# A change to a kernel

A Trainium2 kernel in Tile. Each change is traced through the code before it is run; then its result is given, and at the end why.

## The inputs

From the reference program:

~~~python
kernel_name = 'mk_conv_attn_hybrid_d2_conv_nchw128_5bd47a'
~~~

The reference program's inputs, by name, type and shape:

~~~text
x: float32 [16, 128, 64, 64]
L0_conv_W_in: float32 [128, 512]
L0_conv_conv_w: float32 [256, 4]
L0_conv_conv_b: float32 [256]
L0_conv_W_xproj: float32 [256, 40]
L0_conv_W_dt: float32 [8, 256]
L0_conv_b_dt: float32 [256]
L0_conv_A_log: float32 [256, 16]
L0_conv_D_param: float32 [256]
L0_conv_W_out: float32 [256, 128]
L1_attn_W_kv: float32 [2048, 128]
L1_attn_q_proj: float32 [8, 128]
L1_ffn_gate_w: float32 [64, 128]
L1_ffn_gate_b: float32 [64]
L1_ffn_weight1: float32 [64, 129, 512]
L1_ffn_weight2: float32 [64, 513, 128]
~~~

## The kernel

This version passes the check below. Parts that the changes do not touch are left out, as marked.

~~~python
from contextlib import ExitStack
import concourse.bass as bass
import concourse.tile as tile
from concourse import mybir
from concourse.masks import make_identity
from concourse._compat import with_exitstack
F32 = mybir.dt.float32
BF16 = mybir.dt.bfloat16
AF = mybir.ActivationFunctionType
ALU = mybir.AluOpType
PSUM = bass.MemoryType.PSUM
DRAM = bass.MemoryType.DRAM
P = 128
L = 512
NEG = -3.0e38
# ... lines 16 to 23 left out
def bc(ap, shape):
    return ap.to_broadcast(list(shape))
@with_exitstack
def conv_attn_hybrid(ctx: ExitStack, tc: tile.TileContext, x, w_in, conv_w, conv_b, w_xproj, w_dt, b_dt,
                     a_log, d_param, w_out, w_kv, q_proj, gate_w, gate_b, weight1, weight2, out):
    nc = tc.nc
    NB, C, HH, WW = x.shape
    T = HH * WW
    NBLK = T // L
    CB = L // P
    NCH = T // P
    DI = w_in.shape[1] // 2
    NH2 = DI // P
    R, N = w_dt.shape[0], a_log.shape[1]
    NX = R + 2 * N
    KC = conv_w.shape[1]
    HD = q_proj.shape[0]
    E = gate_w.shape[0]
# ... lines 42 to 45 left out
    assert C == P and O == P and NH2 == 2 and T % L == 0 and 2 * E == P and NB % 2 == 0 and NB <= 32
    x_f = x.rearrange("b c h w -> b c (h w)")
    out_f = out.rearrange("b c h w -> b c (h w)")
    dram = ctx.enter_context(tc.tile_pool(name="dram", bufs=1, space=DRAM))
# ... lines 50 to 52 left out
    o_d = dram.tile([NB, E, O], F32, name="o_d")
    const = ctx.enter_context(tc.tile_pool(name="const", bufs=1))
    ident = const.tile([P, P], F32, name="ident")
    make_identity(nc, ident)
    ones = const.tile([P, P], F32, name="ones")
    nc.gpsimd.memset(ones, 1.0)
    mean_w = const.tile([P, P], F32, name="mean_w")
    nc.gpsimd.memset(mean_w, 1.0 / C)
    eps = const.tile([P, 1], F32, name="eps")
    nc.gpsimd.memset(eps, 1e-5)
# ... lines 63 to 69 stand in the diff
        cmat = wp.tile([P, P], F32, name="cmat")
        nc.vector.tensor_tensor(cmat, ident, mean_w, ALU.subtract)
        identb = [wp.tile([P, P], BF16, name=f"identb{u}") for u in range(2)]
        nc.vector.tensor_copy(identb[0], ident)
        for u in range(2):
            nc.vector.tensor_copy(identb[1][:, bass.ts(u, 64)], ident[:, bass.ts(1 - u, 64)])
        minusb = wp.tile([P, P], BF16, name="minusb")
        nc.vector.tensor_scalar(minusb, ident, -1.0, None, ALU.mult)
        ident_hd = wp.tile([P, P], F32, name="ident_hd")
        nc.vector.tensor_scalar(ident_hd, ident, float(HD), None, ALU.mult)
# ... lines 80 to 89 left out
        wx = wp.tile([P, NH2, NX], F32, name="wx")
        wdt = wp.tile([R, DI], F32, name="wdt")
        wo = wp.tile([P, NH2, C], F32, name="wo")
        a_neg = wp.tile([P, NH2, N], F32, name="a_neg")
        cb = wp.tile([P, NH2], F32, name="cb")
        bdt = wp.tile([P, NH2], F32, name="bdt")
        dpar = wp.tile([P, NH2], F32, name="dpar")
        wk = wp.tile([P, HD, P], F32, name="wk")
        wv = wp.tile([P, HD, P], F32, name="wv")
        q1 = wp.tile([P, 4, 2, CB, 32], F32, name="q1")
        e1 = wp.tile([P, CB * 4, 2, 32], F32, name="e1")
        lh = wp.tile([P, L], BF16, name="lh")
        rh = wp.tile([P, 4, L], BF16, name="rh")
# ... lines 103 to 108 stand in the diff
        nc.vector.memset(negc, NEG)
        nc.vector.memset(q1, 0.0)
        nc.vector.memset(e1, 0.0)
        nc.vector.memset(carry, 0.0)
        nc.vector.memset(lh, 0.0)
        for u in range(2):
            rows = slice(64 * u, 64 * u + 64)
            nc.vector.tensor_reduce(negc[rows, :], ident[rows, 64 * u + 12 : 64 * u + 15], mybir.AxisListType.X, ALU.add)
        nc.vector.tensor_scalar(lh, lh, negc, None, ALU.subtract)
        nc.vector.memset(rh, 0.0)
        for x in range(4):
            for u in range(2):
                rows = slice(64 * u, 64 * u + 64)
                nc.vector.tensor_reduce(negc[rows, :], ident[rows, 64 * u + 3 * x : 64 * u + 3 * x + 3],
                                        mybir.AxisListType.X, ALU.add)
            nc.vector.tensor_scalar(rh[:, x, :], rh[:, x, :], negc, None, ALU.subtract)
        for c in range(CB):
            nc.vector.tensor_reduce(negc, ident.rearrange("p (j r) -> p r j", r=32)[:, c : c + 6 : 5, :],
                                    mybir.AxisListType.XY, ALU.add)
            nc.vector.tensor_scalar(off[:, c : c + 1], negc, 1.0, -OFF, ALU.subtract, ALU.mult)
        nc.vector.memset(negc, NEG)
        nc.sync.dma_start(wz, w_in[:, DI:])
        nc.sync.dma_start(wx, w_xproj.rearrange("(a p) j -> p a j", p=P))
        nc.sync.dma_start(wdt, w_dt)
        nc.sync.dma_start(wo, w_out.rearrange("(a p) j -> p a j", p=P))
        nc.sync.dma_start(a_neg, a_log.rearrange("(a p) n -> p a n", p=P))
        with nc.allow_non_contiguous_dma(reason="three small vectors"):
            nc.sync.dma_start(cb, conv_b.rearrange("(a p) -> p a", p=P))
            nc.sync.dma_start(bdt, b_dt.rearrange("(a p) -> p a", p=P))
            nc.sync.dma_start(dpar, d_param.rearrange("(a p) -> p a", p=P))
        nc.scalar.activation(a_neg, a_neg, AF.Exp)
        nc.vector.tensor_scalar(a_neg, a_neg, -1.0, None, ALU.mult)
        with tc.tile_pool(name="prep", bufs=1) as prep:
# ... lines 142 to 146 left out
            mask_ps = ps.tile([P, L], F32, tag="ps", name="mask_ps")
# ... lines 148 to 153 left out
            for k in range(KC):
                nc.vector.tensor_tensor(wc[:, k, :], wxs, cw[:, :, k], ALU.mult)
            qn = prep.tile([HD, P], F32, name="qn")
            nc.sync.dma_start(qn, q_proj)
            qt_ps = ps.tile([P, L], F32, tag="ps", name="qt_ps")
            nc.tensor.transpose(qt_ps[:, :HD], qn, ident[:HD, :HD])
            for g in range(2):
                for c in range(CB):
                    nc.vector.tensor_copy(q1[:, :, g, c, 5 * g + c], qt_ps[:, 4 * g : 4 * g + 4])
            kvn = prep.tile([P, HD, 2, C], F32, name="kvn")
            nc.sync.dma_start(kvn, w_kv.rearrange("(h d two) c -> d h two c", h=HD, two=2))
            for j, dst in ((0, wk), (1, wv)):
                for g in range(HD // 4):
                    tp = ps.tile([P, 4, P], F32, tag="ps", name="kvt_ps")
                    for h in range(4):
                        nc.tensor.transpose(tp[:, h, :], kvn[:, 4 * g + h, j, :], ident)
                    nc.vector.tensor_copy(dst[:, bass.ts(g, 4), :], tp)
        xp = st.enter_context(tc.tile_pool(name="xp", bufs=1))
        xsp = st.enter_context(tc.tile_pool(name="xsp", bufs=2))
# ... lines 173 to 179 stand in the diff
        vp_ = st.enter_context(tc.tile_pool(name="vp", bufs=2))
        a1 = st.enter_context(tc.tile_pool(name="a1", bufs=1))
        stp = st.enter_context(tc.tile_pool(name="stp", bufs=2))
        bcd = st.enter_context(tc.tile_pool(name="bcd", bufs=3, space=DRAM))
        NK = NB * NBLK
        blocks, gn, res, att = {}, {}, {}, {}
        def load_exp():
            tc.keep_in_program_order(nc.scalar.preload_act_table_set(EXP_LN))
        def softplus(out_, in_, bias):
            ACT.activation(out_, in_, AF.Softplus, bias=bias)
        def bank(name):
            return ps.tile([P, L], F32, tag="ps", name=name)
        def short(name):
            return tmp.tile([P, L], F32, tag="tmp", name=name)
        def gn_load(b, i):
            if i == 0:
                gn[b] = dict(stats=stp.tile([P, NBLK, 6], F32, tag="stats", name="stats"))
            t = short("xs")
            SP.dma_start(t, x_f[b, :, bass.ts(i, L)])
            gn[b]["t"] = t
        def gn_stats(b, i):
            DVE.bn_stats(gn[b]["stats"][:, i, :], gn[b]["t"])
        def gn_end(b, part):
            w = gn[b]
            if part == 0:
                w["mv"] = stp.tile([P, 2], F32, tag="mv", name="mv")
                w["gs"] = stp.tile([P, 5], F32, tag="gs", name="gs")
                DVE.bn_aggr(w["mv"], w["stats"].rearrange("p a b -> p (a b)"))
            mv, gs = w["mv"], w["gs"]
            if part == 1:
                w["gp"] = bank("gn_ps")
                PE.matmul(w["gp"][:, 0:1], gmat, mv[:, 0:1], start=True, stop=True)
                ACT.copy(gs[:, 0:1], w["gp"][:, 0:1])
            if part == 2:
                DVE.tensor_tensor(gs[:, 1:2], mv[:, 0:1], gs[:, 0:1], ALU.subtract)
                DVE.scalar_tensor_tensor(gs[:, 1:2], gs[:, 1:2], gs[:, 1:2], mv[:, 1:2], ALU.mult, ALU.add)
            if part == 3:
                w["gp"] = bank("gn_ps2")
                PE.matmul(w["gp"][:, 0:1], gmat, gs[:, 1:2], start=True, stop=True)
                ACT.activation(gs[:, 2:3], w["gp"][:, 0:1], AF.Ln, bias=eps)
                ACT.activation(gs[:, 3:4], gs[:, 2:3], AF.Exp, scale=-0.5)
            if part == 4:
                DVE.tensor_scalar(gs[:, 4:5], gs[:, 0:1], gs[:, 3:4], -1.0, ALU.mult, ALU.mult)
# ... lines 223 to 233 left out
        def norm_block(k):
            w = blocks[k]
            t, gs = w["xb"], gn[w["b"]]["gs"]
            t = t[:, KC - 1 :] if w["i"] == 0 else t
            ACT.activation(t, t, AF.Identity, bias=gs[:, 4:5], scale=gs[:, 3:4])
        def conv(k, a):
            w = blocks[k]
            pt = w[f"xs{a}"] = bank("xs_ps")
            for t in range(KC):
                PE.matmul(pt, wc[:, t, bass.ts(a, P)], w["xb"][:, t : t + L], start=(t == 0), stop=(t == KC - 1))
        def conv_silu(k):
            w = blocks[k]
            xc = w["xc"] = mp.tile([P, NH2, L], F32, tag="xc", name="xc")
            for a in range(NH2):
# ... lines 248 to 254 stand in the diff
                ACT.activation(z[:, a, :], pt, AF.Silu)
        def xproj(k):
            w = blocks[k]
            pt = bank("dbl_ps")
            for a in range(NH2):
                PE.matmul(pt[:NX, :], wx[:, a, :], w["xc"][:, a, :], start=(a == 0), stop=(a == NH2 - 1))
            dbl = w["dbl"] = m1.tile([NX, L], F32, tag="dbl", name="dbl")
            ACT.copy(dbl, pt[:NX, :])
        def store_bc(k):
            w = blocks[k]
            w["bcs"] = bcd.tile([2 * N, L], F32, tag="bcs", name="bcs")
# ... lines 266 to 276 stand in the diff
            DVE.tensor_tensor(du, w["delta"], w["xc"], ALU.mult)
        def skip(k):
            xc = blocks[k]["xc"]
            for a in range(NH2):
                ACT.activation(xc[:, a, :], xc[:, a, :], AF.Copy, scale=dpar[:, a : a + 1])
        def load_bc(k, n):
            w = blocks[k]
            t = w["bc", n] = bcp.tile([P, 2, L], F32, tag="bc", name="bct")
            SP.dma_start(t, w["bcs"][n : n + N + 1 : N, :].partition_broadcast(P))
        def decay(k, n):
            w = blocks[k]
            da = w["da", n] = dap.tile([P, NH2, L], F32, tag="da", name="da")
            for a in range(NH2):
                ACT.activation(da[:, a, :], w["delta"][:, a, :], AF.Exp, scale=a_neg[:, a, n : n + 1])
        def product(k, n):
            w = blocks[k]
            bx = w["bx"] = bps.tile([P, NH2, L], F32, tag="bx", name="bx")
            DVE.tensor_tensor(bx, w["du"], bc(w["bc", n][:, 0:1, :], [P, NH2, L]), ALU.mult)
        def scan(k, n, between):
            w = blocks[k]
            b, i = w["b"], w["i"]
            if n == 0 and i == 0:
                gn[b]["state"] = stp.tile([P, N, NH2], F32, tag="state", name="state")
            bt, da, bx = w.pop(("bc", n)), w["da", n], w.pop("bx")
            h = w["h", n] = hp_.tile([P, NH2, L], F32, tag="h", name="h")
            for a in range(NH2):
                if a:
                    between(n)
                DVE.tensor_tensor_scan(h[:, a, :], da[:, a, :], bx[:, a, :],
                                       0.0 if i == 0 else gn[b]["state"][:, n, a : a + 1], ALU.mult, ALU.add)
            POOL.tensor_tensor(da, h, bc(bt[:, 1:2, :], [P, NH2, L]), ALU.mult)
        def add_pair(k, n):
            w = blocks[k]
            POOL.dma_start(w["da", n], w.pop(("da", n - 1)), accum_op=ALU.add)
        def keep_state(k, n):
            w = blocks[k]
            h = w.pop(("h", n))
            if w["i"] < NBLK - 1:
                POOL.tensor_copy(gn[w["b"]]["state"][:, n, :], h[:, :, L - 1])
        def add_y(k, n):
# ... lines 317 to 322 left out
            for c in range(L // P):
                for a in range(NH2):
                    PE.matmul(w["y"][:, c, bass.ts(a, P)], src[:, a, bass.ts(c, P)], ident,
# ... lines 326 to 332 left out
        def turn_y(k):
            w = blocks[k]
            for a in range(NH2):
                yb = w[f"yb{a}"] = bank("yb_ps")
                for c in range(L // P):
                    PE.transpose(yb[:, bass.ts(c, P)], w["yt"][:, c, bass.ts(a, P)], ident)
        def gate(k):
            w = blocks[k]
            for a in range(NH2):
                DVE.tensor_tensor(w["z"][:, a, :], w[f"yb{a}"], w["z"][:, a, :], ALU.mult)
# ... lines 343 to 345 left out
        def out_proj(k):
            w = blocks[k]
            w["o"] = bank("o_ps")
            for a in range(NH2):
                PE.matmul(w["o"], wo[:, a, :], w["z"][:, a, :], start=(a == 0), stop=False)
            PE.matmul(w["o"].rearrange("p (j i) -> p j i", j=L // HH), ident, tokens_of(w), start=False, stop=True)
        def load_residual(b, part):
            if part == 0:
                res[b] = xp.tile([P, T], F32, tag="xt", name="xt")
            SP.dma_start(res[b][:, bass.ts(part, T // 4)], x_f[b, :, bass.ts(part, T // 4)])
        def store_residual(b, part):
            SP.dma_start(t1_d[b, :, bass.ts(part, T // 4)], res[b][:, bass.ts(part, T // 4)])
        def put_back(k):
            w = blocks.pop(k)
            ACT.copy(tokens_of(w), w["o"].rearrange("p (j i) -> p j i", j=L // HH))
        def load_x(m, first=False):
# ... lines 362 to 367 left out
            SP.dma_start(s["x"], t1_d[b, :, bass.ts(i, L)])
        def ln_center(m):
            s = att[m]
            s["cen"] = bank("cen_ps")
            PE.matmul(s["cen"], cmat, s.pop("x"), start=True, stop=True)
        def ln_square(m):
            s = att[m]
            s["sq"] = short("sq")
            ACT.activation(s["sq"], s["cen"], AF.Square)
        def ln_var(m):
            s = att[m]
            s["var"] = bank("var_ps")
            PE.matmul(s["var"], mean_w, s.pop("sq"), start=True, stop=True)
        def ln_scale(m):
            s = att[m]
            s["rstd"] = short("rstd")
            ACT.activation(s["rstd"], s.pop("var"), AF.Ln, bias=eps)
            ACT.activation(s["rstd"], s["rstd"], AF.Exp, scale=-0.5)
        def ln_apply(m):
            s = att[m]
            s["xn"] = a1.tile([P, L], F32, tag="xn", name="xn", bufs=2)
            DVE.tensor_tensor(s["xn"], s.pop("cen"), s.pop("rstd"), ALU.mult)
        def key(m, h):
            s = att[m]
            kp = bank("k_ps")
            PE.matmul(kp, wk[:, h, :], s["xn"], start=True, stop=True)
            s["kt", h] = short("kt")
            ACT.activation(s["kt", h], kp, AF.Silu)
# ... lines 396 to 406 stand in the diff
            last = stp.tile([P, 32], F32, tag=f"last_{what}", name=f"last_{what}")
            DVE.transpose(last, local[:, P - 32 :])
            z = zs[what][m % 2]
# ... lines 410 to 416 stand in the diff
                                       last[:, 5 * g : 5 * g + 4], z[:, 5 * g : 5 * g + 1], op0, op1)
            back = stp.tile([P, 32], F32, tag=f"back_{what}", name=f"back_{what}")
            DVE.transpose(back, z)
            return back[:, 31:32]
# ... lines 421 to 433 stand in the diff
            ACT.activation(s["w"], s["x2"][:, 0, :], AF.Exp, scale=-1.0)
# ... lines 435 to 441 stand in the diff
            et = bank("et_ps")
            PE.transpose(et[:, :P], s.pop("w"), ident)
            src = et[:, :P].rearrange("p (j r) -> p r j", r=32)
            dst = e1.rearrange("p (c j) g q -> p c j g q", j=4)
            for g in range(2):
                ACT.copy(dst[:, :, :, g, 5 * g : 5 * g + 4],
                         bc(src[:, 5 * g : 5 * g + 4, :].unsqueeze(3), [P, CB, 4, CB]))
        def score_log(m):
            s = att[m]
            x = s["x2"]
            ACT.activation(x[:, 1, :], s.pop("sum"), AF.Ln, bias=s.pop("before"))
            s["parts"] = a1.tile([P, 3, 2, P], BF16, tag="parts", name="parts")
            ACT.copy(s["parts"][:, 0], x)
        def inverse(m):
            s = att[m]
            s["e"] = a1.tile([P, CB, P], F32, tag="e", name="e", bufs=2)
            for c in range(CB):
                ACT.activation(s["e"][:, c, :], s["x2"][:, 1, :], AF.Exp, bias=off[:, c : c + 1], scale=-1.0)
# ... lines 460 to 466 stand in the diff
        def split(m, part):
            s = att[m]
            ACT.copy(s["parts"][:, part], s["rest"][:, : 2 * P].rearrange("p (w s) -> p w s", s=P))
        def store_parts(m):
            s = att[m]
            s["pd"] = bcd.tile([P, 3, 2, P], BF16, tag="pd", name="pd")
            ACT.dma_start(s["pd"], s.pop("parts"))
        def spread_parts(m):
            s = att[m]
            pd = s.pop("pd").rearrange("p t w s -> t w p s")
# ... lines 477 to 483 left out
        def value(m, c, g):
            s = att[m]
            if g == 0:
                s["v", c] = vp_.tile([P, HD, P], F32, tag="v", name="v")
            hs = bass.ts(g, 4)
            vp = ps.tile([P, 4, P], F32, tag="ps", name="v_ps")
            PE.matmul(vp.rearrange("p h d -> p (h d)"), s["xn"][:, bass.ts(c, P)],
                      wv[:, hs, :].rearrange("p h d -> p (h d)"), start=True, stop=True)
            ACT.activation(s["v", c][:, hs, :], vp, AF.Silu)
        def weights(m, c):
            s = att[m]
            wm = s["wm", c] = a1.tile([P, 2, 2, 2, P], F32, tag="wm", name="wm", bufs=2)
            rp = [bank("w_ps") for _ in range(2)]
            for u in range(2):
                rows = slice(64 * u, 64 * u + 64)
                PE.matmul(rp[u], lh[rows, bass.ts(c, P)], rh[rows, :, bass.ts(c, P)], start=True, stop=True)
            for u in range(2):
                for x in range(2):
                    at, to = slice(64 * (u ^ x), 64 * (u ^ x) + 64), slice(64 * x, 64 * x + 64)
                    n = 64 * x + 64
                    PE.matmul(rp[u].rearrange("p (h t) -> p h t", t=P)[to, :, :n], identb[u][at, to],
                              bc(maskb[u][at, :n].unsqueeze(1), [64, 4, n]), start=False, stop=True, skip_group_check=True)
            for u in range(2):
                ACT.activation(wm[:, u].rearrange("p q g t -> p (q g t)"), rp[u], AF.Exp)
# ... lines 508 to 514 stand in the diff
                PE.matmul(s["o"][:, cols], v[:, h, :], wm[:, j // 2, j % 2, g, :], start=(c % 2 == 0 and h == 0),
                          stop=(h == HD - 1), skip_group_check=True)
            cp = s["cp", c] = bank("carry_ps")
            first = m % NBLK == 0 and c == 0
            for g in range(2):
                for j in range(4):
                    PE.matmul(cp[32 * j : 32 * j + 32, :P], e1[:, 4 * c + j, g, :], v[:, 4 * g + j, :],
                              start=(g == 0), stop=(g == 1))
            if not first:
                PE.matmul(cp[:, :P], ident, carry[:, (c - 1) % 4, :], start=False, stop=True, skip_group_check=True)
        def carry_on(m, c):
            ACT.copy(carry[:, c, :], att[m].pop(("cp", c))[:, :P])
        def attend_before(m, c):
            s = att[m]
            if m % NBLK or c:
                PE.matmul(s["o"][:, bass.ts(c % 2, P)], carry[:, (c - 1) % 4, :], s["e"][:, c, :], start=False,
                          stop=True, skip_group_check=True)
        def add_x(m, half):
            s = att[m]
            PE.matmul(s["o"][:, : L // 2], ident_hd, s["x"][:, bass.ts(half, L // 2)], start=False, stop=True,
                      skip_group_check=True)
        def finish(m, half):
            b, i = divmod(m, NBLK)
            s = att[m] if half == 0 else att.pop(m)
            xs = s["x"][:, bass.ts(half, L // 2)]
# ... lines 540 to 546 stand in the diff
            nonlocal made
            for _ in range(count):
                if made < len(order) and made <= k * N + n + lead and order[made][0] in blocks \
                        and "delta" in blocks[order[made][0]]:
                    decay(*order[made])
                    made += 1
        for i in range(NBLK):
            gn_load(0, i)
            gn_stats(0, i)
        for i in range(2):
# ... lines 557 to 561 left out
        load_exp()
# ... lines 563 to 565 left out
        conv(0, 0)
        conv(0, 1)
        conv_silu(0)
        xproj(0)
        store_bc(0)
        delta(0)
        delta_x(0)
        load_exp()
        for n in range(LEAD_BC):
            load_bc(0, n)
        decays(0, 0, 6)
        for k in range(NK + LAG + 1):
            b, i = divmod(k, NBLK)
            cur = k if k < NK else None
            prev = k - 1 if 0 <= k - 1 < NK else None
            nxt = k + 1 if k + 1 < NK else None
            m = k - LAG if LAG <= k < NK + LAG else None
            mp_ = k - LAG - 1 if k > LAG else None
            mn = k - LAG + 1 if 0 <= k - LAG + 1 < NK else None
# ... lines 585 to 587 left out
            def between(n):
# ... lines 589 to 595 left out
                if n == 15 and nxt is not None:
                    delta_x(nxt)
            def beside(n):
                if n == 0:
                    if mp_ is not None:
                        attend_before(mp_, 1)
                        add_x(mp_, 0)
                    if m is not None:
                        key(m, 0), key(m, 1), key(m, 2)
                    if mp_ is not None:
                        finish(mp_, 0)
                    if prev is not None:
                        add_y(prev, N - 3)
                if n == 1:
# ... lines 610 to 612 left out
                    if prev is not None:
                        add_y(prev, N - 2)
                        add_y(prev, N - 1)
                    if nxt is not None:
                        norm_block(nxt)
                    if cur is not None:
                        skip(cur)
                    if prev is not None:
                        take_y(prev)
                if n == 2:
                    if m is not None:
                        key(m, 5), key(m, 6), key(m, 7)
                    if prev is not None:
                        turn_y(prev)
                    if cur is not None:
                        add_y(cur, -1)
                if n == 3:
                    if m is not None:
                        score(m, 1)
                    if prev is not None:
                        gate(prev)
                    if mp_ is not None:
                        for x in range(4, 8):
                            value(mp_, x // 2, x % 2)
                if n == 4:
                    load_exp()
                    if m is not None:
# ... lines 640 to 708 stand in the diff
                        load_block(k + 2, ACT)
# ... lines 710 to 752 stand in the diff
                        load_bc(*order[later])
                    scan(cur, n, between)
                    keep_state(cur, n)
                    if n % 2 and n < N - 2:
                        add_pair(cur, n)
                else:
# ... lines 759 to 771 stand in the diff
                if n == 13 and k + 2 < NK:
                    no_tokens(k + 2)
                if n == 10 and m is not None:
                    spread_parts(m)
                if n == 12 and m is not None:
                    load_x(m)
    ff = ctx.enter_context(tc.tile_pool(name="ff", bufs=1))
    pooled = ff.tile([P, E, 32], F32, name="pooled")
    nc.gpsimd.memset(pooled, 0.0)
    with ExitStack() as st:
        PE, DVE, ACT, POOL, SP = (InOrder(tc, e) for e in (nc.tensor, nc.vector, nc.scalar, nc.gpsimd, nc.sync))
# ... lines 783 to 785 left out
        xps = st.enter_context(tc.tile_pool(name="rxps", bufs=2, space=PSUM))
        lps = st.enter_context(tc.tile_pool(name="rlps", bufs=1, space=PSUM))
        sps = st.enter_context(tc.tile_pool(name="rsps", bufs=1, space=PSUM))
        acc = st.enter_context(tc.tile_pool(name="racc", bufs=1, space=PSUM))
        big = st.enter_context(tc.tile_pool(name="big", bufs=2))
        tsp = st.enter_context(tc.tile_pool(name="tsp", bufs=12))
        xnp = st.enter_context(tc.tile_pool(name="xnp", bufs=LATE + 3))
        rp_ = st.enter_context(tc.tile_pool(name="rp", bufs=2))
        def bank():
            return sps.tile([P, CB, P], F32, tag="s", name="s_ps")
        cmat = rp_.tile([P, P], F32, name="cmat2", bufs=1)
        DVE.tensor_tensor(cmat, ident, mean_w, ALU.subtract)
        gn = rp_.tile([E, C], F32, name="gn", bufs=1)
        SP.dma_start(gn, gate_w)
        gb = rp_.tile([P, 1], F32, name="gb", bufs=1)
        for j in range(2):
            SP.dma_start(gb[j * E : (j + 1) * E, :], gate_b.unsqueeze(1))
        gt_ps = bank()
        PE.transpose(gt_ps[:, 0, :E], gn, ident[:E, :E])
        gt = rp_.tile([P, E], F32, name="gt", bufs=1)
        DVE.tensor_copy(gt, gt_ps[:, 0, :E])
        gc_ps = bank()
        PE.matmul(gc_ps[:, 0, :E], cmat, gt, start=True, stop=True)
        gtc = rp_.tile([P, E], F32, name="gtc", bufs=1)
        DVE.tensor_copy(gtc, gc_ps[:, 0, :E])
# ... lines 811 to 813 left out
        def load_tokens(it):
            p, i = divmod(it, NBLK)
            w = blk[it] = {}
            w["t"] = [tsp.tile([P, L], F32, tag="t", name="t") for _ in range(2)]
            for j in range(2):
                SP.dma_start(w["t"][j], t2_d[2 * p + j, :, bass.ts(i, L)])
        def turn(it):
            w = blk[it]
            w["x"] = xps.tile([P, CB, 2, P], F32, tag="x", name="x_ps")
            for c in range(CB):
                for j in range(2):
                    PE.transpose(w["x"][:, c, j, :], w["t"][j][:, bass.ts(c, P)], ident)
        def logits(it):
            w = blk[it]
            w["l"] = lps.tile([P, NG, E], F32, tag="l", name="l_ps")
            for c in range(CB):
                for j in range(2):
                    PE.matmul(w["l"][:, 2 * c + j, :], w["t"][j][:, bass.ts(c, P)], gtc, start=True, stop=True)
            w.pop("t")
        def stats(it):
# ... lines 834 to 836 left out
            for g in range(NG):
                DVE.bn_stats(s6[:, g, :], w["x"][:, g // 2, g % 2, :])
            for g in range(NG):
                DVE.bn_aggr(mv[:, g, :], s6[:, g, :])
# ... lines 841 to 846 left out
        def shifts(it):
            w = blk[it]
            nm = w["nm"] = rp_.tile([P, NG], F32, tag="nm", name="nm", bufs=3)
            DVE.scalar_tensor_tensor(nm, w.pop("mv")[:, :, 0], -1.0, w["rs"], ALU.mult, ALU.mult)
        def scale_logits(it):
            w = blk[it]
            w["ls"] = rp_.tile([P, NG, E], F32, tag="ls", name="ls")
            DVE.tensor_tensor(w["ls"], w.pop("l"), bc(w["rs"].unsqueeze(2), [P, NG, E]), ALU.mult)
        def turn_logits(it):
# ... lines 856 to 861 left out
            lp = bank()
            for c in range(CB):
                PE.transpose(lp[:, c, :], ls[:, bass.ts(c, P)], ident)
            ACT.activation(pair[p]["lg"][:, bass.ts(i, L)], lp.rearrange("p c t -> p (c t)"), AF.Identity, bias=gb)
# ... lines 866 to 872 left out
        def largest_of(it):
            p, i = divmod(it, NBLK)
            if i % 2:
                DVE.max(pair[p]["top4"][:, i // 2, :], pair[p]["lg"][:, bass.ts(i // 2, 2 * L)])
        def choose(p, part):
            w = pair[p]
            if part == 0:
                top = rp_.tile([P, 8], F32, tag="top", name="top")
                DVE.max(top, w["top4"].rearrange("p a b -> p (a b)"))
                neg = rp_.tile([P, 1], F32, tag="neg", name="neg")
                DVE.tensor_scalar(neg, top[:, 0:1], -1.0, None, ALU.mult)
# ... lines 884 to 887 left out
                DVE.match_replace(out=w["rep"], in_to_replace=top, in_values=w["lg"], imm_value=NEG)
            elif part == 1:
                DVE.reciprocal(w["den"], w["den"])
                DVE.tensor_tensor(w["rep"], w["rep"], w["lg"], ALU.not_equal)
            else:
                cols = bass.ts(part - 2, T // 2)
                DVE.scalar_tensor_tensor(w["g"][:, cols], w["g"][:, cols], w["den"], w["rep"][:, cols], ALU.mult,
                                         ALU.mult)
                SP.dma_start(g_d[p, :, cols], w["g"][:, cols])
        def turn_chosen(it):
            p, i = divmod(it, NBLK)
            w = blk[it]
            gp = bank()
            for c in range(CB):
                PE.transpose(gp[:, c, :], pair[p]["g"][:, i * L + c * P : i * L + (c + 1) * P], ident)
            w["gt"] = rp_.tile([P, CB, P], F32, tag="gT", name="gT")
            ACT.copy(w["gt"], gp)
        def pool_chosen(it):
            p, i = divmod(it, NBLK)
            w = blk.pop(it)
            if i == 0:
                pair[p]["pl"] = acc.tile([P, L], F32, tag="pl", name="pl")
            pl = pair[p]["pl"]
            for c in range(CB):
                for j in range(2):
                    PE.matmul(pl[j * E : (j + 1) * E, :P], w["gt"][:, c, j * E : (j + 1) * E], w["xn"][:, c, j, :],
                              start=(i == 0 and c == 0), stop=(i == NBLK - 1 and c == CB - 1))
            if i == NBLK - 1:
                ps = pair[p]["ps"] = rp_.tile([P, P], F32, tag="pls", name="pls")
                ACT.copy(ps, pl[:, :P])
        def turn_pooled(p):
            tp = acc.tile([P, L], F32, tag="plt", name="plt")
            PE.transpose(tp[:, :P], pair.pop(p)["ps"], ident)
            DVE.tensor_copy(pooled[:, :, 2 * p : 2 * p + 2], tp[:, :P].rearrange("p (j e) -> p e j", j=2))
# ... lines 922 to 950 left out
    with ExitStack() as st:
        ps = st.enter_context(tc.tile_pool(name="eps", bufs=2, space=PSUM))
        wpool = st.enter_context(tc.tile_pool(name="ew", bufs=4))
        ep = st.enter_context(tc.tile_pool(name="ep", bufs=1))
        hp = st.enter_context(tc.tile_pool(name="hp", bufs=2))
# ... lines 956 to 961 left out
        nc.vector.tensor_copy(sel, bc(ident[:E, :E].unsqueeze(2), [E, E, 32]))
        for e0 in range(0, E, EG):
# ... lines 964 to 977 left out
            for k in range(NHB):
                nc.tensor.transpose(tps[:, k, :], hs[:, bass.ts(k, P)], ident)
# ... lines 980 to 992 left out
    with ExitStack() as st:
        ps = st.enter_context(tc.tile_pool(name="cps", bufs=4, space=PSUM))
        cp = st.enter_context(tc.tile_pool(name="cp", bufs=2))
        for pr in range(NB // 2):
            on = cp.tile([P, O], F32, tag="on", name="on")
# ... lines 998 to 1000 left out
            for j in range(2):
# ... lines 1002 to 1005 left out
                for i in range(NBLK):
                    sl = bass.ts(i, L)
                    fp = ps.tile([P, L], F32, tag="ps", name="f_ps")
                    nc.tensor.matmul(fp, on[rows, :], g[rows, sl], start=True, stop=True)
                    nc.vector.tensor_tensor(t[:, sl], t[:, sl], fp, ALU.add)
# ... lines 1011 to 1031 left out
~~~

## The check

Each version is built for the chip and then run in the instruction-level simulator with its race detector on. The run must end, and the outputs must be finite and agree with the reference within bounds. A version can fail by a data race, a semaphore race, a deadlock, NaN or inf, wrong values, a read of memory that it has not written, or a refusal by the build. The simulator fills memory that was never written with NaN and refuses most reads of bytes that still belong to an earlier tile. Tile gives a tile its slot at its first write; tiles of one tag take their slots in the order in which the code first writes them, while other ready work may be reordered; a deadlock over slots is found when the kernel is built.

## Change 1, to the kernel above

~~~diff
--- before.py
+++ after.py
@@ -63,7 +63,7 @@
     with ExitStack() as st:
         wp = st.enter_context(tc.tile_pool(name="wp", bufs=1))
         ps = st.enter_context(tc.tile_pool(name="ps", bufs=3, space=PSUM))
-        acc = st.enter_context(tc.tile_pool(name="acc", bufs=1, space=PSUM))
+        bank1 = st.enter_context(tc.tile_pool(name="bank1", bufs=1, space=PSUM))
         yps = st.enter_context(tc.tile_pool(name="yps", bufs=1, space=PSUM))
         bps = st.enter_context(tc.tile_pool(name="bps", bufs=1, space=PSUM))
         PE, DVE, ACT, POOL, SP = (InOrder(tc, e) for e in (nc.tensor, nc.vector, nc.scalar, nc.gpsimd, nc.sync))
@@ -103,6 +103,8 @@
         off = wp.tile([P, CB], F32, name="off")
         carry = wp.tile([P, L // P, P], F32, name="carry")
         negc = wp.tile([P, 1], F32, name="negc")
+        shared = bank1.tile([P, L], F32, name="shared")
+        nc.vector.memset(shared, 0.0)
         zs = {what: [wp.tile([P, 32], F32, name=f"z_{what}{a}") for a in range(2)] for what in ("max", "sum")}
         for z in (*zs["max"], *zs["sum"]):
             nc.gpsimd.memset(z, 0.0)
@@ -173,7 +175,7 @@
         xbp = st.enter_context(tc.tile_pool(name="xbp", bufs=2))
         mp = st.enter_context(tc.tile_pool(name="mp", bufs=2))
         m1 = st.enter_context(tc.tile_pool(name="m1", bufs=1))
-        dap = st.enter_context(tc.tile_pool(name="dap", bufs=13))
+        dap = st.enter_context(tc.tile_pool(name="dap", bufs=12))
         hp_ = st.enter_context(tc.tile_pool(name="hp", bufs=2))
         bcp = st.enter_context(tc.tile_pool(name="bcp", bufs=5))
         tmp = st.enter_context(tc.tile_pool(name="tmp", bufs=6))
@@ -248,7 +250,7 @@
                 ACT.activation(xc[:, a, :], w[f"xs{a}"], AF.Silu, bias=cb[:, a : a + 1])
         def gate_silu(k):
             w = blocks[k]
-            z = w["z"] = m1.tile([P, NH2, L], F32, tag="z", name="z")
+            z = w["z"] = m1.tile([P, NH2, L], F32, tag="z", name="z", bufs=2)
             for a in range(NH2):
                 pt = bank("z_ps")
                 PE.matmul(pt, wz[:, bass.ts(a, P)], w["xb"][:, KC - 1 :], start=True, stop=True)
@@ -266,11 +268,12 @@
             ACT.dma_start(w["bcs"], w["dbl"][R:, :])
         def delta(k):
             w = blocks[k]
-            d = w["delta"] = mp.tile([P, NH2, L], F32, tag="delta", name="delta")
+            w["delta"] = mp.tile([P, NH2, L], F32, tag="delta", name="delta")
+            pt = [bank("dt_ps") for _ in range(NH2)]
             for a in range(NH2):
-                pt = bank("dt_ps")
-                PE.matmul(pt, wdt[:, bass.ts(a, P)], w["dbl"][:R, :], start=True, stop=True)
-                softplus(d[:, a, :], pt, bdt[:, a : a + 1])
+                PE.matmul(pt[a], wdt[:, bass.ts(a, P)], w["dbl"][:R, :], start=True, stop=True)
+            for a in range(NH2):
+                softplus(w["delta"][:, a, :], pt[a], bdt[:, a : a + 1])
         def delta_x(k):
             w = blocks[k]
             du = w["du"] = m1.tile([P, NH2, L], F32, tag="du", name="du")
@@ -396,11 +399,11 @@
         def score(m, g):
             s = att[m]
             if g == 0:
-                s["s"] = acc.tile([P, L], F32, tag="acc", name="s_ps")
+                s["s"] = shared[:, 2 * P : 3 * P]
             kt = [s.pop(("kt", 4 * g + j)) for j in range(4)]
             for c in range(CB):
                 for j in range(4):
-                    PE.matmul(s["s"][32 * j : 32 * j + 32, :P], q1[:, j, g, c, :], kt[j][:, bass.ts(c, P)],
+                    PE.matmul(s["s"][32 * j : 32 * j + 32, :], q1[:, j, g, c, :], kt[j][:, bass.ts(c, P)],
                               start=(g == 0 and c == 0), stop=(g == 1 and c == CB - 1))
         def from_chunks(m, what, local, first, op0, op1, data):
             b, i = divmod(m, NBLK)
@@ -410,7 +413,7 @@
             if i == 0:
                 DVE.memset(z[:, 0:10:5], first)
             else:
-                DVE.tensor_copy(z[:, 0:10:5], gn[b][what][:, 4:14:5])
+                DVE.tensor_reduce(z[:, 0:10:5], gn[b][what][:, 4:14:5].unsqueeze(2), mybir.AxisListType.X, ALU.max)
             gn[b][what] = z
             for g in range(2):
                 DVE.tensor_tensor_scan(z[:, 5 * g + 1 : 5 * g + 5], bc(data[:, 0:1], [P, CB]),
@@ -421,13 +424,13 @@
         def score_max(m):
             s = att[m]
             s["mx"] = a1.tile([P, P], F32, tag="mx", name="mx")
-            DVE.tensor_tensor_scan(s["mx"], bc(negc, [P, P]), s["s"][:, :P], NEG, ALU.max, ALU.max)
+            DVE.tensor_tensor_scan(s["mx"], bc(negc, [P, P]), s["s"], NEG, ALU.max, ALU.max)
         def score_less(m):
             s = att[m]
             mx = s.pop("mx")
             before = from_chunks(m, "max", mx, NEG, ALU.max, ALU.max, negc)
             x = s["x2"] = a1.tile([P, 2, P], F32, tag="x2", name="x2")
-            DVE.scalar_tensor_tensor(x[:, 0, :], mx, before, s["s"][:, :P], ALU.max, ALU.subtract)
+            DVE.scalar_tensor_tensor(x[:, 0, :], mx, before, s["s"], ALU.max, ALU.subtract)
         def score_exp(m):
             s = att[m]
             s["w"] = a1.tile([P, P], F32, tag="w", name="w")
@@ -435,7 +438,7 @@
         def score_sum(m):
             s = att[m]
             s["sum"] = a1.tile([P, P], F32, tag="sum", name="sum")
-            DVE.tensor_tensor_scan(s["sum"], bc(ones[:, 0:1], [P, P]), s["w"], 0.0, ALU.mult, ALU.add)
+            DVE.tensor_tensor_scan(s["sum"], s["w"], shared[:, 3 * P :], 0.0, ALU.add, ALU.add)
             s["before"] = from_chunks(m, "sum", s["sum"], 0.0, ALU.mult, ALU.add, ones)
         def turn_weights(m):
             s = att[m]
@@ -460,7 +463,7 @@
         def rest(m, part):
             s = att[m]
             if part == 1:
-                s["rest"] = bank("rest_ps")
+                s["rest"] = shared
                 PE.matmul(s["rest"][:, : 2 * P], ident, s["x2"].rearrange("p w s -> p (w s)"), start=True, stop=False)
             PE.matmul(s["rest"][:, : 2 * P], minusb, s["parts"][:, part - 1].rearrange("p w s -> p (w s)"), start=False,
                       stop=True, skip_group_check=part > 1)
@@ -508,7 +511,7 @@
         def attend(m, c):
             s = att[m]
             if c % 2 == 0:
-                s["o"] = acc.tile([P, L], F32, tag="acc", name="ao_ps")
+                s["o"] = shared
             cols, v, wm = bass.ts(c % 2, P), s.pop(("v", c)), s.pop(("wm", c))
             for h in range(HD):
                 g, j = divmod(h, 4)
@@ -540,7 +543,7 @@
             ACT.activation(xs, s["o"][:, : L // 2], AF.Copy, scale=1.0 / HD)
             ACT.dma_start(t2_d[b, :, i * L + half * (L // 2) : i * L + (half + 1) * (L // 2)], xs)
         LAG = NBLK + 1
-        LEAD, LEAD_BC = 8, 3
+        LEAD, LEAD_BC = 7, 3
         order = [(k, n) for k in range(NK) for n in range(N)]
         made = 0
         def decays(k, n, count, lead=LEAD):
@@ -640,69 +643,59 @@
                         score_max(m)
                     if mp_ is not None:
                         weights(mp_, 2)
+                    if nxt is not None:
+                        conv(nxt, 0)
+                    decays(k, n, 2)
                     if ends is not None:
                         gn_end(ends, 1)
                 if n == 5:
                     if mp_ is not None:
                         attend(mp_, 2)
+                    if m is not None:
+                        score_exp(m)
+                    if mp_ is not None:
+                        carry_on(mp_, 2)
+                        attend_before(mp_, 2)
+                    if mp_ is not None:
                         weights(mp_, 3)
-                    if m is not None:
-                        score_exp(m)
-                    if prev is not None:
-                        out_proj(prev)
+                    decays(k, n, 2)
+                if n == 6:
+                    if nxt is not None:
+                        conv(nxt, 1)
+                    if mp_ is not None:
+                        attend(mp_, 3)
+                        attend_before(mp_, 3)
+                        add_x(mp_, 1)
                     decays(k, n, 2)
                     if mp_ is not None:
-                        carry_on(mp_, 2)
-                if n == 6:
-                    if mp_ is not None:
-                        attend(mp_, 3)
-                        attend_before(mp_, 2)
-                    if nxt is not None:
-                        conv(nxt, 0)
-                    decays(k, n, 2)
-                    if prev is not None:
-                        put_back(prev)
-                    if mp_ is not None:
                         carry_on(mp_, 3)
+                        finish(mp_, 1)
                     if ends is not None:
                         gn_end(ends, 3)
                 if n == 7:
-                    if mp_ is not None:
-                        attend_before(mp_, 3)
-                        add_x(mp_, 1)
                     if m is not None:
                         score_log(m)
                         rest(m, 1)
                     decays(k, n, 2)
                     if m is not None:
                         split(m, 1)
+                        inverse(m)
                     if nxt is not None:
-                        conv(nxt, 1)
-                    if m is not None:
+                        conv_silu(nxt)
+                    if m is not None:
+                        turn_weights(m)
                         rest(m, 2)
-                        inverse(m)
-                    if mp_ is not None:
-                        finish(mp_, 1)
-                    if m is not None:
                         split(m, 2)
                         store_parts(m)
-                    if nxt is not None:
-                        conv_silu(nxt)
                     if ends is not None:
                         gn_end(ends, 4)
                 if n == 8:
-                    if m is not None:
-                        turn_weights(m)
-                        value(m, 0, 0)
                     if nxt is not None:
                         xproj(nxt)
                         store_bc(nxt)
                     if m is not None:
-                        value(m, 0, 1)
+                        value(m, 0, 0), value(m, 0, 1)
                 if n == 9:
-                    if mn is not None:
-                        ln_center(mn)
-                        ln_square(mn)
                     if cur is not None:
                         gate_silu(cur)
                     if k + 2 < NK:
@@ -710,43 +703,51 @@
                     if m is not None:
                         value(m, 1, 0), value(m, 1, 1)
                 if n == 10:
-                    if mn is not None:
-                        ln_var(mn)
                     if nxt is not None:
                         delta(nxt)
+                    if prev is not None:
+                        out_proj(prev)
                     load_exp()
+                    if prev is not None:
+                        put_back(prev)
+                if n == 11:
+                    if m is not None:
+                        weights(m, 0)
                     if mn is not None:
-                        ln_scale(mn)
+                        ln_center(mn)
+                        ln_square(mn)
+                    decays(k, n, 2)
                 if n == 12:
-                    if m is not None:
-                        weights(m, 0)
-                if n == 13:
                     if m is not None:
                         attend(m, 0)
                         attend_before(m, 0)
                         weights(m, 1)
+                    if mn is not None:
+                        ln_var(mn)
+                        ln_scale(mn)
                     decays(k, n, 2)
                     if m is not None:
                         carry_on(m, 0)
+                if n == 13:
+                    if m is not None:
+                        attend(m, 1)
+                    decays(k, n, 2)
+                    if m is not None:
+                        carry_on(m, 1)
                 if n == 14:
                     if mn is not None:
                         ln_apply(mn)
-                    if m is not None:
-                        attend(m, 1)
                     decays(k, n, 2)
-                    if m is not None:
-                        carry_on(m, 1)
                 if n == 15:
                     if stat is not None:
                         gn_stats(*stat)
+                    decays(k, n, 2)
             for n in range(N):
                 if cur is not None:
                     product(cur, n)
                 if ends is not None and n == 2:
                     gn_end(ends, 0)
                 beside(n)
-                if n in (4, 11, 12, 15):
-                    decays(k, n, 2)
                 if cur is not None:
                     later = k * N + n + LEAD_BC
                     if later < NK * N:
@@ -759,13 +760,11 @@
                     between(n)
                 if cur is not None and n >= 4 and n % 2 == 0:
                     add_y(cur, n - 3)
-                if 8 <= n <= 11 and i == 0 and prev is not None:
-                    store_residual(b - 1, n - 8)
-                if 14 <= n <= 15 and i == 0 and cur is not None:
-                    load_residual(b, n - 14)
-                if n < 2 and i == 1 and cur is not None:
-                    load_residual(b, n + 2)
-                if n == 7 and mn is not None:
+                if 12 <= n and i == 0 and prev is not None:
+                    store_residual(b - 1, n - 12)
+                if 2 <= n <= 5 and i == 1 and cur is not None:
+                    load_residual(b, n - 2)
+                if n == 10 and mn is not None:
                     load_x(mn, True)
                 if n == 8 and stat is not None:
                     gn_load(*stat)
~~~

### Trace

1. The hunks, in order.
   - PSUM pool `acc` becomes `bank1`. One tile `shared` of [128,512] F32 (one 2 KiB bank) gets a DVE memset.
   - `dap` goes from 13 to 12 buffers, and `z` goes to 2 buffers.
   - `delta` issues both `dt_ps` matmuls before the softplus calls.
   - `score` writes `shared` columns 256:384. `score_sum` takes columns 384:512 as zeros. `from_chunks` copies by a max-reduce over one element.
   - `rest` and `attend` use `shared` columns 0:256.
   - `LEAD` goes from 8 to 7.
   - The schedule moves `conv`, `out_proj`, `put_back`, `turn_weights`, `finish`, `ln_center`, `ln_var`, `ln_scale`, `weights`, `attend`, the residual transfers and `load_x`.

2. Does `start` in one part of `shared` destroy another? The Trainium skill's PSUM page says a first matmul clears written bits over the whole bank in its quadrants, but not the data.
   - `score(m,1)` ends the score group at n=3. `attend(mp_,2)` starts at n=5, so the finished scores keep their data.
   - `attend(mp_,3)` has `start=False` on columns 128:256. The start at c=2 left those bits clear, so its first write overwrites and later ones add.
   - `finish(mp_,1)` at n=6 precedes `rest(m,1)` at n=7. `rest(m,2)` follows with no start in between.
   - `attend(m,0)` starts at n=12. `attend_before(mp_,1)`, `add_x` and `finish` run at n=0 of the next trip. The printed score, part 1, is at n=3; part 0 is on an omitted line. `key(m,0..2)` at n=0 does not complete the four keys that part 0 pops, so it must come later than those printed calls.
   The uses are separated.

3. Are columns 384:512 zero? Only `nc.vector.memset(shared, 0.0)` writes them, since every matmul above stops at column 384. The new scan computes `w + state + 0`, the same prefix sum, with one PSUM input on DVE. The max over a one-element axis is a copy. Both close.

4. Space: `dap` loses 2*512*4 = 4096 bytes per partition and `z` gains 4096, so the sum is unchanged. The bank pool stays one bank.

5. Does `dap` with 12 slots suffice at lead 7? The first trip begins with 6 made.
   - The count reaches 8, 10, 12, 14 at n=4..7, then 16, 18, 20, 22, 23 at n=11..15. Scans at 8..11 are covered.
   - A middle trip begins with 7 and reaches 15 at n=7. Live then are 5, 6 and 7..14, ten slots.
   - At n=14, live are 11, 13 and 14..21, again ten. The last trip with a block to scan makes its own decays in the same way, and none for a next block.
   Twelve is enough.

6. Moved buffers. `z` of prev is read by `out_proj` at n=10, after `gate_silu(cur)` at n=9; two buffers cover this. `load_residual` now runs at i==1, n=2..5, before `out_proj(prev)` at n=10 first needs that batch. `store_residual` at n=12..15 follows `put_back` at n=10. `load_x(mn, True)` at n=10 precedes that store in program order. It also preceded it before the change (7 against 8), and the deciding lines of `load_x` are left out, so no finding rests on it.

7. Tag `ps` has three slots: `ps = ... bufs=3`. Count the live banks where calls moved.
   - n=4: `weights(mp_,2)` takes two, then `conv(nxt,0)` takes one: three.
   - n=5: conv0 and `carry_ps`. `carry_on(mp_,2)` now releases the carry before `weights(mp_,3)` takes two: three.
   - n=6: conv0, conv1 and `carry_ps`: three, with the carry released before `gn_end(ends, 3)`.
   - n=7: `conv_silu` frees both convs before `turn_weights`.
   - n=10: two `dt_ps`, then `o_ps`: three.

8. n=11: `weights(m,0)` takes two and its Exps free them. `ln_center(mn)` then takes `cen_ps`. That bank is read by `ln_square` and finally by `ln_apply`, `s.pop("cen"), s.pop("rstd")`, at n=14. So `cen_ps` is held across n=12.

9. n=12, with m and mn both present (first at k=LAG, m=0, mn=1):
   - `attend(m, 0)` writes `carry_ps`: slots are cen, carry.
   - `weights(m, 1)` writes rp[0]: cen, carry, rp0. All three are in use.
   - rp[1] needs a fourth slot. Which of the three can be released?

10. Test each holder.
   - rp0 is released by its Exp, which needs the `maskb` matmuls. They follow the rp[1] matmul on `PE`, an `InOrder` engine.
   - carry is released by `carry_on(m, 0)`, an ACT copy issued after the Exps of `weights(m, 1)`, after `ln_scale` and after the decays. ACT stands at the Exp of rp0.
   - cen is released by `ln_apply` on DVE, which needs `rstd` from `ln_scale` on ACT. That needs `var` from `ln_var`, whose matmul comes after `weights(m, 1)` on PE and whose bank is a later tile of the same tag.
   Each release waits on the rp[1] write.

11. The old order also had cen, carry, rp0 and rp1 at n=13, four banks in three slots. There `ln_var` and `ln_scale` ran at n=10, so `rstd` was already made. DVE could walk through scan 13 and product 14 to `ln_apply` without PE or ACT progress, since the decays 13 and 14 were issued earlier. That freed cen and rp[1] got its slot. The change puts `ln_var(mn)` and `ln_scale(mn)` after `weights(m, 1)`, which removes that exit.

12. The body of `InOrder` is among the omitted lines. Its name, and `tc.keep_in_program_order` used for the table load, indicate program order per engine. If ACT could let the carry copy overtake the Exps, the cycle would open; that is the remaining doubt.

13. Forecast: numerics, zero regions, decay slots and space close. The slot cycle at n=12 is independent of timing under in-order engines and would be met when slots are assigned at build. A deadlock is expected first.

Verdict before the run: it deadlocks (chance of passing: 14 in 100).

### Result

The version deadlocked.

~~~text
DeadlockException: Deadlock detected!
Tile w_ps_3922 (needed by I-3924, InstMatmult from kernel.py::23) is waiting for a slot of tag 'ps' of pool 'ps' (bufs=3); all of that tag's slots are held by carry_ps_3911, cen_ps_3883, w_ps_3921.
Tile bct_4058 (needed by I-4059, InstDMACopy from kernel.py::23) is waiting for a slot of tag 'bc' of pool 'bcp' (bufs=5); all of that tag's slots are held by bct_3893, bct_3943, bct_3987, bct_4002, bct_4023.
If the tiles on a line above must be live at the same time, raise bufs= for their tag or give some of them another tag.
  line 1027, in kernel: with _tile.TileContext(nc) as tc:
~~~

## Trying a fix

Steps 8 to 10 found it: `w_ps_3922` is rp[1] of `weights(m, 1)` at n=12, and the holders are `carry_ps_3911`, `cen_ps_3883` and `w_ps_3921`, its own rp[0]. Releasing carry before `weights`, as n=5 does, needs no fourth slot; moving `ln_var` forward still would.

~~~diff
--- before.py
+++ after.py
@@ -721,4 +721,5 @@
                     if m is not None:
                         attend(m, 0)
+                        carry_on(m, 0)
                         attend_before(m, 0)
                         weights(m, 1)
@@ -727,6 +728,4 @@
                         ln_scale(mn)
                     decays(k, n, 2)
-                    if m is not None:
-                        carry_on(m, 0)
                 if n == 13:
                     if m is not None:
~~~

The carry copy now needs only `attend(m, 0)`, so `cen_ps` and the two `w_ps` banks fill exactly three slots. The Exps free two before `var_ps` and the n=13 carry. `carry_on(m, 0)` writes chunk 0, while `attend_before(m, 0)` reads chunk 3, so values stay. The `dap` counts do not change. What remains is a fault hidden by the deadlock, in the moved residual transfers, the left-out `load_x` lines or the shared bank. Chance of passing: 77 in 100.

The patched version passed the check.

The pass confirms that the slot cycle is gone and that no hidden fault showed; the patched version was not run on a chip. The patch cures the fault. Besides `attend(m, 0)`, in-order ACT puts the carry copy behind the n=11 Exps, `ln_square(mn)` and decays, but none of these waits on `weights(m, 1)`. The clause that moving `ln_var` forward "still would" need a fourth slot goes too far. The version before the change had the same four tiles and passed with three slots, because `rstd` was ready and `ln_apply` could free `cen_ps`, as step 11 says. Moving `ln_var` and `ln_scale` ahead of `weights(m, 1)` might thus also have opened the cycle; it was not tried.

## Why change 1 failed

The rule, from message and code: when a tile waits for a slot, the release of at least one of the slots must not depend on the waiter or on work queued behind it. Before the change `rstd` was made ahead of the two-bank call, so `ln_apply` could still run and free a bank.

The `bct` line is likely a consequence: scan 14 comes after the blocked `ln_apply` on DVE, so the loads running ahead fill their slots. It is gone with the first line.

On a chip. The build stops while the instructions are being ordered, so no program exists and nothing reaches a chip.

The trace in hindsight. The forecast was right, and steps 8 to 11 decided it. Step 12 rested on the left-out body of `InOrder`; the reported deadlock settles that doubt, since an overtaking carry copy would have opened the cycle. Step 2 placed score part 0, and step 6 left `load_x` open, on omitted lines; the deadlock settled neither, and the patched version passes with both uses kept. The trace did not foresee the `bct` line.

To carry over. When calls that take tiles of one tag are reordered, count the live tiles at each call that takes a slot; where the count exceeds `bufs`, check that some holder's release chain does not run through work queued behind that call.
